# A change to a kernel

A Trainium2 kernel in raw Bass for eight cores. Each change is traced through the code before it is run; then its result is given, and at the end why.

## The inputs

From the reference program:

~~~python
kernel_name = 'mk_cond_resid_d2_seqx_r2_cf0125'
_drawn_inputs = setup_inputs
def setup_inputs(seed: int=0):
    np.random.seed(seed)
    _w = jnp.asarray
    def _rec_inputs():
        import jax
        import jax.numpy as jnp
        _rk = jax.random.key(seed)
        x = -7.109e-05 + 0.9999 * jax.random.normal(jax.random.fold_in(_rk, 1), (128, 128, 1024), jnp.float32)
        _lenS = 128 - jax.random.randint(jax.random.fold_in(_rk, 7), (128,), 0, max(1, 128 // 4) + 1, jnp.int32)
        _lenS2 = 128 - jax.random.randint(jax.random.fold_in(_rk, 8), (128,), 0, max(1, 128 // 4) + 1, jnp.int32)
        itok_B_0_7 = jax.random.randint(jax.random.fold_in(_rk, 11), (128,), 0, 8, jnp.int32)
        itok_B_0_6 = jax.random.randint(jax.random.fold_in(_rk, 12), (128,), 0, 7, jnp.int32)
        return (x, itok_B_0_7, itok_B_0_6)
    x, itok_B_0_7, itok_B_0_6 = _rec_inputs()
    def _L0_cond_setup():
        import jax, jax.numpy as jnp
        import numpy as np
        B, C, D, T, N_SUBJECTS = (128, 128, 128, 1024, 8)
        key = jax.random.key(seed)
        kx, ks, kw = jax.random.split(key, 3)
        x = jax.random.normal(kx, (B, C, T), dtype=jnp.float32)
        subjects = jax.random.randint(ks, (B,), 0, N_SUBJECTS, dtype=jnp.int64)
        weights = jax.random.normal(kw, (N_SUBJECTS, C, D), dtype=jnp.float32) * (1.0 / C ** 0.5)
        return {'x': x, 'subjects': subjects, 'weights': weights}
    _L0_cond_all = _L0_cond_setup()
    _L0_cond_in = {k: v for k, v in _L0_cond_all.items() if k in ('weights',)}
    del _L0_cond_all
    def _L1_cond_setup():
        import jax, jax.numpy as jnp
        import numpy as np
        B, T, D_IN, D_OUT = (16, 1024, 1024, 1024)
        N_ADAPTERS, RANK = (8, 16)
        key = jax.random.key(seed)
        k_x, k_w, k_a, k_b, k_s, k_idx = jax.random.split(key, 6)
        x = jax.random.normal(k_x, (B, T, D_IN), dtype=jnp.float32)
        W = jax.random.normal(k_w, (D_OUT, D_IN), dtype=jnp.float32) * (1.0 / np.sqrt(D_IN))
        A = jax.random.normal(k_a, (N_ADAPTERS, RANK, D_IN), dtype=jnp.float32) * 0.02
        Bm = jax.random.normal(k_b, (N_ADAPTERS, D_OUT, RANK), dtype=jnp.float32) * 0.02
        scalings = jnp.ones((N_ADAPTERS,), dtype=jnp.float32)
        adapter_idx = jax.random.randint(k_idx, (B,), 0, N_ADAPTERS, dtype=jnp.int32)
        return {'x': x, 'W': W, 'A': A, 'Bm': Bm, 'scalings': scalings, 'adapter_idx': adapter_idx}
    _L1_cond_all = _L1_cond_setup()
    _L1_cond_in = {k: v for k, v in _L1_cond_all.items() if k in ('W', 'A', 'Bm', 'scalings')}
    del _L1_cond_all
    return {'x': x, 'itok_B_0_7': itok_B_0_7, 'itok_B_0_6': itok_B_0_6, 'L0_cond_weights': _L0_cond_in['weights'], 'L1_cond_W': _L1_cond_in['W'], 'L1_cond_A': _L1_cond_in['A'], 'L1_cond_Bm': _L1_cond_in['Bm'], 'L1_cond_scalings': _L1_cond_in['scalings']}
def setup_inputs(seed=0):
    import zlib
    import numpy as np
    out = dict(_drawn_inputs(seed))
    spreads = {'L1_cond_scalings': (1.0, 0.2)}
    factors = {}
    for name, (base, spread) in spreads.items():
        noise = np.random.default_rng([zlib.crc32(name.encode()), seed]).standard_normal(out[name].shape)
        drawn = base * np.exp(spread * noise) if base else spread * noise
        out[name] = jnp.asarray(drawn.astype(out[name].dtype))
    for name, factor in factors.items():
        out[name] = (out[name] * factor).astype(out[name].dtype)
    return out
~~~

## The kernel

This version passes the check below. Parts that the changes do not touch are left out, as marked.

~~~python
from contextlib import ExitStack
import concourse.bass as bass
from concourse import mybir
ALU = mybir.AluOpType
ACT = mybir.ActivationFunctionType
F32 = mybir.dt.float32
F32R = mybir.dt.float32r
I32 = mybir.dt.int32
CORES = 8
# ... lines 10 to 16 stand in the diff
BLOCKS_M = ["B11", "B12", "B22", "B21"]
PRODUCTS = ["P1", "P2", "P5", "P4", "P6", "P7", "P3"]
RANKED = 4
# ... lines 20 to 22 left out
FIRST = [("P1", "B11", "b"), ("P2", "B21", "b"), ("P7", "B11", "c"), ("P4", "B21", "c"),
         ("P1", "B12", "a"), ("P2", "B22", "a"), ("P7", "B12", "b"), ("P4", "B22", "b")]
FIRST_LEFTS = ["P1", "P2", "P7", "P4"]
# ... lines 26 to 31 stand in the diff
    PAIRS, _, _, KH, C = x.shape
    HALF = wt.shape[-1]
    D = w0.shape[1]
# ... lines 35 to 50 stand in the diff
        def sb(name, shape, dt=F32, scope=ctx):
            return scope.enter_context(nc.sbuf_tensor(name, shape, dt))
        def sem(name):
# ... lines 54 to 62 stand in the diff
        left_lo = sb("left_lo", [P, LEFT_RING, KH, C], F32R)
        g_raw = sb("g_raw", [P, 2, D])
        g_now = sb("g_now", [P, 2, 2, 2, D], F32R)
        a_raw = sb("a_raw", [P, 2, KT * RANK])
# ... lines 67 to 83 stand in the diff
        ids_landed = sem("ids_landed")
        m_landed = {b: [sem(f"{b}_landed{h}") for h in range(2)] for b in BLOCKS_M}
# ... lines 86 to 106 left out
        z_done = sems("z_done", U_BLOCKS)
# ... lines 108 to 110 left out
        quad_hi_ready = [sem(f"quad_hi_ready{i}") for i in range(2)]
        quad_lo_ready = [sem(f"quad_lo_ready{i}") for i in range(2)]
        first_quad_hi_ready, first_quad_lo_ready = sem("first_quad_hi_ready"), sem("first_quad_lo_ready")
        b_hi_ready = [sem(f"b_hi_ready{s}") for s in range(2)]
        b_lo_ready = [sem(f"b_lo_ready{s}") for s in range(2)]
        r_part_saved, r_summed = sem("r_part_saved"), sem("r_summed")
        r_hi_ready = [sem(f"r_hi_ready{s}") for s in range(2)]
        r_lo_ready = [sem(f"r_lo_ready{s}") for s in range(2)]
        r_mixed = [sem(f"r_mixed{s}") for s in range(2)]
# ... lines 120 to 140 stand in the diff
            return quad_columns(i, i + 1, 2 + i)
        def x_block(name):
            return x_in[:, BLOCKS_X.index(name), :]
# ... lines 144 to 150 left out
        TABLE_OF = {"B11": "P1", "B21": "P2", "B12": "B12", "B22": "P3"}
        def wait_over(eng, name):
            for p in {"B11": ["P5"], "B12": ["P5", "P7"], "B22": ["P5", "P7", "P6"]}[name]:
                eng.wait_ge(table_hi[p], 2)
                eng.wait_ge(table_lo[p], 2)
            eng.wait_ge(t_ready["T4" if name == "B22" else "T2"], 2)
# ... lines 157 to 164 stand in the diff
            return z_out[:, m % Z_RING, :] if m < len(u_seq) - 1 else chain[:, 2, :]
        def wait_left_source(eng, n):
            g, p = seq[n]
            if g == 0:
                eng.wait_ge(x_landed["A21" if p == "P7" else LEFT[p]], 16)
            elif LEFT[p] in BLOCKS_X:
                eng.wait_ge(x_landed[LEFT[p]], 16 * (g + 1))
            else:
                eng.wait_ge(sum_ready[LEFT[p]], g)
        def wait_left_free(eng, n):
            if n >= LEFT_RING:
# ... lines 176 to 178 left out
                else:
                    eng.wait_ge(first_done, len(FIRST) - len(FIRST_LEFTS) + FIRST_LEFTS.index(p) + 1)
        def wait_table_source(eng, p, h):
            if p in TABLE_SUM:
                eng.wait_ge(t_ready[TABLE_SUM[p]], h + 1)
            elif TABLE_SOURCE[p] in m_biased:
                eng.wait_ge(m_biased[TABLE_SOURCE[p]], HK * (h + 1))
# ... lines 186 to 197 stand in the diff
            def load_x(name, g):
                if g:
                    p = {"A11": "P1", "A12": "P2", "A21": "P7", "A22": "P4"}[name]
                    sp.wait_ge(left_hi_ready[p], g)
                    sp.wait_ge(left_lo_ready[p], g)
                    if g > 1:
                        sp.wait_ge(sum_ready[{"A11": "S3", "A12": "S4", "A21": "S3", "A22": "S1"}[name]], g - 1)
                sp.dma_start(x_block(name), x[g, BLOCKS_X.index(name)].rearrange("p k c -> p (k c)")).then_inc(x_landed[name], 16)
# ... lines 206 to 208 left out
            def store_z(name, g):
                m = u_index(name, g)
                sp.wait_ge(z_copied[name], g + 1)
                sp.dma_start(out[2 * g + SAMPLE_OF[name], :, HALF_OF[name] * HALF:(HALF_OF[name] + 1) * HALF],
                             z_place(m)).then_inc(z_stored[m % Z_RING], 16)
# ... lines 214 to 217 left out
            for name in ("B21", "B12", "B22"):
# ... lines 219 to 222 left out
                if name == "B21":
                    load_x("A21", 0)
# ... lines 225 to 247 stand in the diff
        @block.gpsimd
        def _(pool):
            def gather(to, table_ap, which, b, landed, started=None):
# ... lines 251 to 270 left out
            def gather_b(s, g):
                if g:
                    pool.wait_ge(b_hi_ready[s], g)
                    pool.wait_ge(b_lo_ready[s], g)
                gather(b_raw[:, s, :], b_rows, 2, 2 * g + s, b_landed[s])
# ... lines 276 to 349 left out
            make_sum("S3", 1)
            gather_g(1)
# ... lines 352 to 361 stand in the diff
                    make_sum("S2", g + 1)
                    differ_a(g + 1)
# ... lines 364 to 367 left out
        def _(act):
            def split_left(n):
                if n < len(seq):
                    g, p = seq[n]
                    wait_left_source(act, n)
                    wait_left_free(act, n)
                    nc.scalar.copy(left_hi[:, n % LEFT_RING, :, :].rearrange("p k c -> p (k c)"), left_source(p))\
                      .then_inc(left_hi_ready[p], 1)
# ... lines 376 to 381 left out
            def save_p1(g):
# ... lines 383 to 387 left out
                nc.scalar.copy(by_piece(chain[:, 0, :]), acc_data("c")).then_inc(p1_saved, 1)
            def split_u(name, g):
                if g == 0:
                    act.wait_ge(first_done, 2 * FIRST_BLOCKS.index(name) + 2)
                    if name == "C21":
                        act.wait_ge(r_summed, 1)
# ... lines 394 to 399 stand in the diff
                    source = by_piece(chain[:, {"C21": 0, "C12": 1, "C22": 2}[name], :])
                wait_u_free(act, name, g)
                nc.scalar.copy(by_piece(u_part(name, g, 0)), source).then_inc(u_hi_ready[name], 1)
            def split_piece(c):
                wait_u_free(act, "C12", PAIRS - 1)
                act.wait_ge(c_summed["C12"], PAIRS - 1 + c)
                nc.scalar.copy(by_piece(u_part("C12", PAIRS - 1, 0))[:, c, :], by_piece(chain[:, 1, :])[:, c, :])\
                  .then_inc(u_hi_ready["C12"], 1)
            def split_quads(group, g):
                if g == 1 and group == 0:
                    act.wait_ge(first_done, 4)
                elif g > 1:
                    for p in (("P1", "P2", "P5"), ("P4",))[group]:
                        act.wait_ge(product_done[p], g - 1)
                if group == 0:
# ... lines 415 to 426 stand in the diff
                    act.wait_ge(z_done["C12" if g > 2 else "C22"], g - 1)
                nc.scalar.copy(g_now[:, g % 2, :, 0, :], g_raw[:, :, :]).then_inc(g_hi_ready, 1)
            def split_b(s, g):
# ... lines 430 to 436 stand in the diff
                        act.wait_ge(product_done["P2"], g)
                    else:
                        act.wait_ge(first_done, 2)
                    source = acc_rank("c" if g else "b")
                else:
                    act.wait_ge(r_summed, g + 1)
# ... lines 443 to 449 stand in the diff
                    act.wait_ge(z_done["C12" if s == 0 else "C21" if g > 1 else "C22"], g)
                nc.scalar.copy(stack[:, s, :], r_mix_bank(s, g)).then_inc(stack_hi_ready[s], 1)
            def copy_z(name, g):
                m = u_index(name, g)
                act.wait_ge(z_done[name], g + 1)
                if m == len(u_seq) - 1:
                    act.wait_ge(u_lo_ready["C22"], PAIRS)
                elif m >= Z_RING:
                    act.wait_ge(z_stored[m % Z_RING], 16 * (m // Z_RING))
                else:
                    wait_over(act, "B11")
                nc.scalar.copy(z_place(m), z_bank(m)).then_inc(z_copied[name], 1)
            act.dma_start(ids[:, :], tokens).then_inc(ids_landed, 16)
            def first_pair():
# ... lines 464 to 475 left out
                split_u("C11", 0)
                split_r(0, 0)
# ... lines 478 to 495 stand in the diff
                split_b(1, 0)
# ... lines 497 to 510 stand in the diff
                fill_stack(1, g - 1)
# ... lines 512 to 518 stand in the diff
            def pair(g):
                n = len(FIRST_LEFTS) + len(PRODUCTS) * (g - 1) + AHEAD
                last = g == PAIRS - 1
                if g > 1:
                    pair_start(g)
                else:
# ... lines 525 to 547 stand in the diff
            first_pair()
            for g in range(1, PAIRS):
# ... lines 550 to 556 left out
        def _(dve):
            def split_left(n):
                if n < len(seq):
                    g, p = seq[n]
                    wait_left_source(dve, n)
                    wait_left_free(dve, n)
                    dve.wait_ge(left_hi_ready[p], lefts(p, g))
                    nc.vector.tensor_tensor(left_lo[:, n % LEFT_RING, :, :].rearrange("p k c -> p (k c)"), left_source(p),
                                            left_hi[:, n % LEFT_RING, :, :].rearrange("p k c -> p (k c)"), ALU.subtract)\
                      .then_inc(left_lo_ready[p], 1)
# ... lines 567 to 570 left out
                nc.vector.tensor_tensor(m_block("B11", h), m_block("B12", h), m_block("B11", h), ALU.subtract)\
# ... lines 572 to 577 left out
            def sum_chain(name, g):
# ... lines 579 to 581 left out
                if name in ("U2", "U3"):
                    dve.wait_ge(p1_saved, g)
                    if g > 1:
                        before = {"U2": "C12", "U3": "C22"}[name]
                        dve.wait_ge(u_hi_ready[before], g)
                        dve.wait_ge(u_lo_ready[before], g)
                    else:
                        wait_over(dve, {"U2": "B12", "U3": "B22"}[name])
                else:
                    dve.wait_ge(u2_ready if name == "C12" else u3_ready, g)
                ready = {"U2": u2_ready, "U3": u3_ready}.get(name) or c_summed[name]
                nc.vector.tensor_tensor(by_piece(chain[:, to, :]), acc_data(n), by_piece(chain[:, other, :]), ALU.add)\
                  .then_inc(ready, 1)
# ... lines 595 to 602 stand in the diff
                    source = by_piece(chain[:, {"C21": 0, "C12": 1, "C22": 2}[name], :])
                nc.vector.tensor_tensor(by_piece(u_part(name, g, 1)), source, by_piece(u_part(name, g, 0)), ALU.subtract)\
# ... lines 605 to 625 stand in the diff
                    dve.wait_ge(r_summed, g)
                nc.vector.tensor_copy(r_sum[:, 0, :], acc_rank("b")).then_inc(r_part_saved, 1)
            def sum_r(g):
                if g == 0:
                    dve.wait_ge(first_done, 4)
                    nc.vector.tensor_copy(r_sum[:, 1, :], acc_rank("c")).then_inc(r_summed, 1)
# ... lines 632 to 634 left out
                dve.wait_ge(r_lo_ready[1], g)
                nc.vector.tensor_tensor(r_sum[:, 1, :], acc_rank("a"), r_sum[:, 0, :], ALU.add).then_inc(r_summed, 1)
# ... lines 637 to 649 stand in the diff
            def sum_piece(c):
                dve.wait_ge(u2_ready, PAIRS - 1)
                dve.wait_ge(product_done["P3"], PAIRS - 1 + c)
                nc.vector.tensor_tensor(last_c[:, c, :], acc_data("b")[:, c, :], last_c[:, c, :], ALU.add)\
                  .then_inc(c_summed["C12"], 1)
            def split_piece(c):
                wait_u_free(dve, "C12", PAIRS - 1)
                dve.wait_ge(u_hi_ready["C12"], PAIRS + c)
# ... lines 658 to 664 stand in the diff
            dve.wait_ge(ident_ready, 2)
            def first_pair():
# ... lines 667 to 684 left out
                split_table("P3", 0)
                split_table("P3", 1)
# ... lines 687 to 703 stand in the diff
                split_table("P6", 0)
                split_b(1, 0)
                split_table("P6", 1)
# ... lines 707 to 714 stand in the diff
                split_table("P4", 1)
                split_g(1)
            def pair_start(g):
                n = len(FIRST_LEFTS) + len(PRODUCTS) * (g - 1) + AHEAD
                sum_chain("C12", g - 1)
                fill_stack(1, g - 1)
# ... lines 721 to 727 stand in the diff
                last = g == PAIRS - 1
# ... lines 729 to 732 left out
                split_left(n + 2)
# ... lines 734 to 752 stand in the diff
                    split_g(g + 1)
# ... lines 754 to 762 left out
                    split_piece(1)
# ... lines 764 to 770 stand in the diff
        @block.tensor
        def _(pe):
            mm = nc.tensor.matmul
            def multiply_last(to, n, p):
                hi, lo = table(p)
                for b in range(2):
                    for k in range(KH):
# ... lines 778 to 784 stand in the diff
            def multiply(to, n, i, p, ranked_from, starts, made=False, before=None):
                hi, lo = table(p)
                for k in range(KH):
# ... lines 788 to 790 left out
                    if before and k == before[0]:
# ... lines 792 to 802 stand in the diff
                return done
            def first_product(q):
                p, name, n = FIRST[q]
                left, right = FIRST_LEFTS.index(p), TABLE_OF[name]
# ... lines 807 to 813 left out
                if q in (2, 3):
                    pe.wait_ge(first_quad_hi_ready, q - 1)
                    pe.wait_ge(first_quad_lo_ready, q - 1)
                if q == 6:
                    pe.wait_ge(u_lo_ready["C11"], 1)
                    pe.wait_ge(r_lo_ready[0], 1)
                ranked_from = (HK, 0, 0, 0)[q] if q < 4 else KH
                done = multiply(acc[n], left, q % 2, right, ranked_from, q % 2 == 0, made=True,
# ... lines 822 to 829 stand in the diff
                i, n = PRODUCTS.index(p), seq.index((g, p))
                pe.wait_ge(left_hi_ready[p], lefts(p, g))
                pe.wait_ge(left_lo_ready[p], lefts(p, g))
                if i < RANKED:
# ... lines 834 to 846 stand in the diff
                    else:
                        pe.wait_ge(u_lo_ready["C12"], 1)
                if p == "P7":
                    pe.wait_ge(u2_ready, g)
                if p == "P4":
                    pe.wait_ge(u3_ready, g)
                if p == "P5":
                    if g > 1:
                        pe.wait_ge(c_summed["C12"], g - 1)
                    else:
                        pe.wait_ge(u_lo_ready["C22"], 1)
                if p == "P3":
                    pe.wait_ge(c_summed["C22"], g)
                    pe.wait_ge(r_part_saved, g)
                if n == len(seq) - 1:
                    multiply_last(acc[ACCUMULATOR[p]], n, p)
                else:
                    multiply(acc[ACCUMULATOR[p]], n, i, p, 0 if i < RANKED else KH, p in ("P1", "P5", "P6"), made=g == 1)\
                        .then_inc(product_done[p], 1)
            def mix_r(s, g):
                pe.wait_ge(r_hi_ready[s], g + 1)
                pe.wait_ge(r_lo_ready[s], g + 1)
                pe.wait_ge(g_lo_ready, g + 1)
# ... lines 870 to 876 stand in the diff
                done.then_inc(r_mixed[s], 1)
            def mix_u(name, g, pieces=1):
# ... lines 879 to 885 stand in the diff
                    before_g, before = u_seq[i - 2]
                    pe.wait_ge(z_copied[before], before_g + 1)
                for c in range(pieces):
                    cols = slice(c * HALF // pieces, (c + 1) * HALF // pieces)
                    pe.wait_ge(u_hi_ready[name], g + 1 + c)
                    pe.wait_ge(u_lo_ready[name], g + 1 + c)
# ... lines 892 to 903 stand in the diff
                    mm(z_ps[:, 0, 0:P], ident[:, :], ident[:, :], start=True, stop=True)
            def first_pair():
# ... lines 906 to 911 left out
                mix_r(1, 0)
# ... lines 913 to 958 stand in the diff
def kernel(x, itok_B_0_7, itok_B_0_6, L0_cond_weights, L1_cond_W, L1_cond_A, L1_cond_Bm, L1_cond_scalings):
    import numpy as np
    import concourse.bacc as bacc
    from concourse.bass_utils import run_bass_kernel_spmd
    x, W, A, Bm = (np.asarray(a) for a in (x, L1_cond_W, L1_cond_A, L1_cond_Bm))
    w0, scalings = np.asarray(L0_cond_weights), np.asarray(L1_cond_scalings)
    subjects, adapters = np.asarray(itok_B_0_7), np.asarray(itok_B_0_6)
    NB, C, T = x.shape
    NA, RANK, _ = A.shape
    O = W.shape[0]
    per, KT = NB // CORES, T // P
    x_t = np.ascontiguousarray(x.reshape(NB // 2, 2, C, 2, KT // 2, P).transpose(0, 1, 3, 5, 4, 2)
# ... lines 971 to 980 stand in the diff
        tokens = np.concatenate([np.tile(subjects[mine], (P, 1)), np.tile(adapters[mine], (P, 1)), partition], axis=1)
        maps.append({"x": x_t[core * per // 2:(core + 1) * per // 2], "tokens": np.ascontiguousarray(tokens),
# ... lines 983 to 989 left out
~~~

## The check

Each version is built for the chip and then run in the instruction-level simulator with its race detector on. The run must end, and the outputs must be finite and agree with the reference within bounds. A version can fail by a data race, a semaphore race, a deadlock, NaN or inf, wrong values, a read of memory that it has not written, or a refusal by the build. The simulator fills memory that was never written with NaN and refuses most reads of bytes that still belong to an earlier tile. The race detector takes semaphore waits and drains, with what follows from them, as order. Queue order serves between TensorE's matmuls and transposes, except in the row-tile case below; on another engine it does not order a compute instruction's write after an earlier compute instruction's read, whatever the distance. It also counts as data races, when nothing orders them, two engines on one PSUM bank and 32-partition quadrant, reads included; two matmuls from different row tiles of one tiling mode into one bank and quadrant; and two Pool instructions in which different Q7 cores both read or both write the same 16 partitions, the cores being counted from each operand's start partition. A wait on an engine's compute instruction covers its earlier compute instructions. Most reads of SBUF or PSUM bytes last written under another tensor's name are refused, padding included.

## Change 1, to the kernel above

~~~diff
--- before.py
+++ after.py
@@ -10,7 +10,6 @@
 P = 128
 BANK = 512
 LEFT_RING = 5
-U_RING = 3
 Z_RING = 2
 WARM_UP = 14
 BLOCKS_X = ["A11", "A12", "A21", "A22"]
@@ -26,6 +25,10 @@
 FIRST_ACCUMULATOR = {"C11": "b", "C21": "c", "C12": "a", "C22": "b"}
 FIRST_BLOCKS = ["C11", "C21", "C12", "C22"]
 U_BLOCKS = ["C11", "C22", "C21", "C12"]
+U_HOMES = ["C11", "C12", "C21"]
+MIXED_FIRST = ["C11", "C12", "C21", "C22"]
+MIXED = ["C22", "C21", "C11", "C12"]
+MIXED_LAST = ["C11", "C22", "C21", "C12"]
 SAMPLE_OF = {"C11": 0, "C12": 0, "C21": 1, "C22": 1}
 HALF_OF = {"C11": 1, "C12": 0, "C21": 1, "C22": 0}
 def cond_resid_kernel(nc, x, tokens, w0, wt, a_rows, b_rows, out):
@@ -35,16 +38,16 @@
     NB = 2 * PAIRS
     KT = 2 * KH
     RANK = a_rows.shape[1] // KT
-    QUAD = 2 * RANK
     O = 2 * HALF
     PIECE = HALF // 2
-    COPIES = P // QUAD
-    SPARE = QUAD + PIECE
+    COPIES = P // RANK
+    QUARTER = 2 * RANK
+    SPARE = RANK + PIECE
     AHEAD = LEFT_RING - 1
     HK = KH // 2
-    assert PAIRS > 2 and C == D == P and HALF == BANK and COPIES == 4 and SPARE + P <= BANK and KH == 4
+    assert PAIRS > 2 and C == D == P and HALF == BANK and QUARTER == 32 and SPARE + P <= BANK and KH == 4
     seq = [(g, p) for g in range(PAIRS) for p in (ORDER if g else FIRST_LEFTS)]
-    u_seq = [(g, c) for g in range(PAIRS) for c in (U_BLOCKS if g else FIRST_BLOCKS)]
+    u_seq = [(g, c) for g in range(PAIRS) for c in (MIXED_LAST if g == PAIRS - 1 else MIXED if g else MIXED_FIRST)]
     def lefts(p, g):
         return g + (p in FIRST_LEFTS)
     with ExitStack() as ctx:
@@ -54,9 +57,8 @@
             return ctx.enter_context(nc.semaphore(name))
         def sems(name, keys):
             return {k: sem(f"{name}_{k}") for k in keys}
-        m_quad = sb("m_quad", [P, RANKED, KH, QUAD + HALF], F32R)
-        m_hi = sb("m_hi", [P, len(PRODUCTS) - RANKED, KH, HALF], F32R)
-        m_lo = sb("m_lo", [P, len(PRODUCTS), KH, HALF], F32R)
+        m_quad = sb("m_quad", [P, 2, RANKED, KH, RANK + HALF], F32R)
+        m_plain = sb("m_plain", [P, 2, len(PRODUCTS) - RANKED, KH, HALF], F32R)
         x_in = sb("x_in", [P, len(BLOCKS_X), KH * C])
         s_sum = sb("s_sum", [P, 2, KH * C])
         left_hi = sb("left_hi", [P, LEFT_RING, KH, C], F32R)
@@ -67,17 +69,17 @@
         ident = sb("ident", [P, P])
         ids = sb("ids", [P, 2 * NB + 2], I32)
         rows = sb("rows", [P, 3, NB], I32)
-        r_hi = sb("r_hi", [P, COPIES, QUAD], F32R)
-        r_lo = sb("r_lo", [P, COPIES, QUAD], F32R)
-        r_sum = sb("r_sum", [P, 2, QUAD])
+        r_hi = sb("r_hi", [P, COPIES, RANK], F32R)
+        r_lo = sb("r_lo", [P, COPIES, RANK], F32R)
+        r_sum = sb("r_sum", [P, 2, RANK])
         stack = sb("stack", [P, 2, P], F32R)
-        u_first = sb("u_first", [P, 2, HALF], F32R)
-        b_raw = sb("b_raw", [P, 2, O + 1])
-        b_now = sb("b_now", [P, 2, O], F32R)
+        u_three = sb("u_three", [P, len(U_HOMES), 2, HALF], F32R)
+        b_raw = sb("b_raw", [P, 2, HALF + 2])
+        b_now = sb("b_now", [P, 2, HALF], F32R)
         with ExitStack() as prep:
             m_raw = sb("m_raw", [P, len(BLOCKS_M), KH, HALF], F32, prep)
         z_out = sb("z_out", [P, Z_RING, HALF])
-        u_rest = sb("u_rest", [P, U_RING - 1, 2, HALF], F32R)
+        u_fourth = sb("u_fourth", [P, 2, HALF], F32R)
         chain = sb("chain", [P, 3, HALF])
         acc = {n: ctx.enter_context(nc.psum_tensor(f"acc_{n}", [P, 2, BANK], F32)) for n in "abc"}
         z_ps = ctx.enter_context(nc.psum_tensor("z_ps", [P, 2, BANK], F32))
@@ -120,21 +122,23 @@
         stack_hi_ready = [sem(f"stack_hi_ready{s}") for s in range(2)]
         stack_lo_ready = [sem(f"stack_lo_ready{s}") for s in range(2)]
         def acc_data(n):
-            return acc[n][:, :, QUAD:QUAD + PIECE]
+            return acc[n][:, :, RANK:RANK + PIECE]
         def by_piece(ap):
             return ap.rearrange("p (b c) -> p b c", b=2)
         def acc_rank(n):
-            return acc[n][:, 0, 0:QUAD]
+            return acc[n][:, 0, 0:RANK]
         def r_mix_bank(s, g):
             return acc["ca"[s]][:, 0, SPARE:SPARE + P] if g else z_ps[:, s, 0:P]
         def table(p):
             i = PRODUCTS.index("P4" if p == "B12" else p)
-            hi = m_quad[:, i, :, QUAD:QUAD + HALF] if i < RANKED else m_hi[:, i - RANKED, :, :]
-            return hi, m_lo[:, i, :, :]
+            if i < RANKED:
+                return [m_quad[:, part, i, :, RANK:RANK + HALF] for part in range(2)]
+            return [m_plain[:, part, i - RANKED, :, :] for part in range(2)]
         def quad_columns(first, last, start):
             flat = a_raw[:, :, :].rearrange("p s (k r) -> p (s k) r", r=RANK)
             n = (last - first) * KH
-            return m_quad[:, first:last, :, 0:QUAD].rearrange("p o k r -> p (o k) r"), flat[:, start * KH:start * KH + n, :]
+            hi, lo = [m_quad[:, part, first:last, :, 0:RANK].rearrange("p o k r -> p (o k) r") for part in range(2)]
+            return hi, lo, flat[:, start * KH:start * KH + n, :]
         def quads(group):
             return quad_columns(0, 3, 0) if group == 0 else quad_columns(3, 4, 3)
         def first_quads(i):
@@ -157,8 +161,7 @@
         def u_index(name, g):
             return u_seq.index((g, name))
         def u_part(name, g, part):
-            i = u_index(name, g) % U_RING
-            return u_first[:, part, :] if i == 0 else u_rest[:, i - 1, part, :]
+            return u_three[:, U_HOMES.index(name), part, :] if name in U_HOMES else u_fourth[:, part, :]
         def z_bank(m):
             return z_ps[:, m % 2, :] if m < len(u_seq) - 1 else acc["c"][:, 1, :]
         def z_place(m):
@@ -186,12 +189,10 @@
             else:
                 eng.wait_ge(m_landed[TABLE_SOURCE[p]][h], 16)
         def wait_u_free(eng, name, g):
-            i = u_index(name, g)
-            if i >= U_RING:
-                before_g, before = u_seq[i - U_RING]
-                eng.wait_ge(z_done[before], before_g + 1)
-            elif i:
-                wait_over(eng, ("B11", "B12")[i - 1])
+            if g:
+                eng.wait_ge(z_done[name], g)
+            elif name not in U_HOMES:
+                wait_over(eng, "B11")
         block = ctx.enter_context(nc.Block())
         @block.sync
         def _(sp):
@@ -225,23 +226,26 @@
                     load_x("A22", 0)
             for name in ("A11", "A21", "A22", "A12"):
                 load_x(name, 1)
+            load_x("A11", 2)
             store_z("C11", 0)
-            load_x("A11", 2)
-            store_z("C21", 0)
             store_z("C12", 0)
             load_x("A21", 2)
+            store_z("C21", 0)
+            store_z("C22", 0)
             load_x("A12", 2)
-            store_z("C22", 0)
             load_x("A22", 2)
-            store_z("C11", 1)
             for g in range(2, PAIRS):
+                for name in MIXED[:2]:
+                    store_z(name, g - 1)
                 if g + 1 < PAIRS:
-                    for name in ("A11", "A21", "A12", "A22"):
+                    for name in ("A11", "A21"):
                         load_x(name, g + 1)
-                for name in U_BLOCKS[1:]:
+                for name in MIXED[2:]:
                     store_z(name, g - 1)
-                store_z("C11", g)
-            for name in U_BLOCKS[1:]:
+                if g + 1 < PAIRS:
+                    for name in ("A12", "A22"):
+                        load_x(name, g + 1)
+            for name in MIXED_LAST:
                 store_z(name, PAIRS - 1)
             for i in range(Z_RING):
                 sp.wait_ge(z_stored[i], 16 * (len(U_BLOCKS) * PAIRS // Z_RING))
@@ -352,10 +356,10 @@
             make_sum("S4", 1)
             bias_g(1)
             for g in range(1, PAIRS):
-                gather_b(0, g)
+                gather_b(1, g)
                 if g + 1 < PAIRS:
                     gather_a(g + 1)
-                gather_b(1, g)
+                gather_b(0, g)
                 if g + 1 < PAIRS:
                     gather_g(g + 1)
                     make_sum("S1", g + 1)
@@ -394,6 +398,7 @@
                     source = acc_data(FIRST_ACCUMULATOR[name] if g == 0 else "c")
                 elif name == "C11":
                     act.wait_ge(product_done["P2"], g)
+                    act.wait_ge(r_lo_ready[0], g + 1)
                     source = acc_data("c")
                 else:
                     act.wait_ge(c_summed[name], g)
@@ -415,12 +420,12 @@
                     act.wait_ge(a_landed, 32 * (g + 1))
                 else:
                     act.wait_ge(a_differed, g)
-                cols, raw = quads(group)
-                nc.scalar.copy(cols[:, :, RANK:QUAD], raw).then_inc(quad_hi_ready[group], 1)
+                hi, _, raw = quads(group)
+                nc.scalar.copy(hi, raw).then_inc(quad_hi_ready[group], 1)
             def split_first_quads(i):
                 act.wait_ge(first_done, i + 1)
-                cols, raw = first_quads(i)
-                nc.scalar.copy(cols[:, :, RANK:QUAD], raw).then_inc(first_quad_hi_ready, 1)
+                hi, _, raw = first_quads(i)
+                nc.scalar.copy(hi, raw).then_inc(first_quad_hi_ready, 1)
             def split_g(g):
                 act.wait_ge(g_biased, g + 1)
                 if g >= 2:
@@ -430,7 +435,8 @@
                 act.wait_ge(b_landed[s], 16 * (g + 1))
                 if g:
                     act.wait_ge(z_done["C12" if s == 0 else "C21" if g > 1 else "C22"], g)
-                nc.scalar.activation(b_now[:, s, :], b_raw[:, s, 0:O], ACT.Copy, scale=b_raw[:, s, O:O + 1]).then_inc(b_hi_ready[s], 1)
+                nc.scalar.activation(b_now[:, s, :], b_raw[:, s, 0:HALF], ACT.Copy, scale=b_raw[:, s, HALF + 1:HALF + 2])\
+                  .then_inc(b_hi_ready[s], 1)
             def split_r(s, g):
                 if s == 0:
                     if g:
@@ -443,7 +449,7 @@
                     source = r_sum[:, 1, :]
                 if g + s:
                     act.wait_ge(r_mixed[1 - s], g + s)
-                nc.scalar.copy(r_hi[:, :, :], source.unsqueeze(1).to_broadcast([P, COPIES, QUAD])).then_inc(r_hi_ready[s], 1)
+                nc.scalar.copy(r_hi[:, :, :], source.unsqueeze(1).to_broadcast([P, COPIES, RANK])).then_inc(r_hi_ready[s], 1)
             def fill_stack(s, g):
                 act.wait_ge(r_mixed[s], g + 1)
                 if g:
@@ -478,18 +484,19 @@
                 split_table("P3")
                 fill_stack(0, 0)
                 split_r(1, 0)
+                split_u("C21", 0)
                 split_table("P5")
                 split_b(0, 0)
                 fill_stack(1, 0)
+                split_u("C12", 0)
                 split_table("P7")
-                split_u("C21", 0)
                 split_left(4)
                 split_quads(0, 1)
                 split_table("P6")
                 split_u("C22", 0)
-                split_u("C12", 0)
+                split_left(5)
                 copy_z("C11", 0)
-                split_left(5)
+                copy_z("C12", 0)
             def second_pair_start():
                 split_left(6)
                 save_p1(1)
@@ -497,14 +504,13 @@
                 split_left(7)
                 split_left(8)
                 split_quads(1, 1)
-                copy_z("C21", 0)
+                split_r(0, 1)
                 split_u("C11", 1)
-                split_r(0, 1)
-                copy_z("C12", 0)
                 split_left(9)
                 split_table("P4")
+                copy_z("C21", 0)
+                copy_z("C22", 0)
                 split_g(1)
-                copy_z("C22", 0)
             def pair_start(g):
                 n = len(FIRST_LEFTS) + len(PRODUCTS) * (g - 1) + AHEAD
                 save_p1(g)
@@ -512,7 +518,6 @@
                 split_u("C12", g - 1)
                 split_left(n)
                 split_left(n + 1)
-                split_u("C11", g)
                 split_r(0, g)
                 copy_z("C22", g - 1)
                 copy_z("C21", g - 1)
@@ -525,23 +530,24 @@
                     second_pair_start()
                 split_left(n + 2)
                 split_left(n + 3)
-                split_b(0, g)
-                if last:
-                    split_b(1, g)
-                if g > 1:
-                    copy_z("C12", g - 1)
+                split_b(1, g)
                 if not last:
                     split_quads(0, g + 1)
                 split_left(n + 4)
+                if g > 1:
+                    copy_z("C11", g - 1)
+                    copy_z("C12", g - 1)
+                    split_u("C11", g)
+                split_b(0, g)
                 fill_stack(0, g)
                 split_u("C22", g)
                 split_left(n + 5)
                 if not last:
                     split_g(g + 1)
-                    split_b(1, g)
+                else:
+                    copy_z("C11", g)
                 split_u("C21", g)
                 split_r(1, g)
-                copy_z("C11", g)
                 split_left(n + 6)
                 if not last:
                     split_quads(1, g + 1)
@@ -595,8 +601,8 @@
             def split_u(name, g):
                 wait_u_free(dve, name, g)
                 dve.wait_ge(u_hi_ready[name], g + 1)
-                if name == "C11":
-                    dve.wait_ge(r_hi_ready[0], g + 1)
+                if name == "C11" and g == 0:
+                    dve.wait_ge(r_hi_ready[0], 1)
                 if g == 0 or name == "C11":
                     source = acc_data(FIRST_ACCUMULATOR[name] if g == 0 else "c")
                 else:
@@ -605,21 +611,20 @@
                   .then_inc(u_lo_ready[name], 1)
             def split_quads(group, g):
                 dve.wait_ge(quad_hi_ready[group], g + 1 - group)
-                cols, raw = quads(group)
-                nc.vector.tensor_tensor(cols[:, :, 0:RANK], raw, cols[:, :, RANK:QUAD], ALU.subtract).then_inc(quad_lo_ready[group], 1)
+                hi, lo, raw = quads(group)
+                nc.vector.tensor_tensor(lo, raw, hi, ALU.subtract).then_inc(quad_lo_ready[group], 1)
             def split_first_quads(i):
                 dve.wait_ge(first_quad_hi_ready, i + 1)
-                cols, raw = first_quads(i)
-                nc.vector.tensor_tensor(cols[:, :, 0:RANK], raw, cols[:, :, RANK:QUAD], ALU.subtract).then_inc(first_quad_lo_ready, 1)
+                hi, lo, raw = first_quads(i)
+                nc.vector.tensor_tensor(lo, raw, hi, ALU.subtract).then_inc(first_quad_lo_ready, 1)
             def split_g(g):
                 dve.wait_ge(g_hi_ready, g + 1)
                 nc.vector.tensor_tensor(g_now[:, g % 2, :, 1, :], g_raw[:, :, :], g_now[:, g % 2, :, 0, :], ALU.subtract)\
                   .then_inc(g_lo_ready, 1)
             def split_b(s, g):
                 dve.wait_ge(b_hi_ready[s], g + 1)
-                low = b_now[P // 2:P, s, :]
-                nc.vector.scalar_tensor_tensor(low, b_raw[P // 2:P, s, 0:O], b_raw[P // 2:P, s, O:O + 1], low, ALU.mult, ALU.subtract)\
-                  .then_inc(b_lo_ready[s], 1)
+                nc.vector.scalar_tensor_tensor(b_now[:, s, :], b_raw[:, s, 0:HALF], b_raw[:, s, HALF:HALF + 1], b_now[:, s, :],
+                                               ALU.mult, ALU.subtract).then_inc(b_lo_ready[s], 1)
             def save_r_part(g):
                 dve.wait_ge(product_done["P5"], g)
                 if g > 1:
@@ -637,13 +642,13 @@
             def split_r(s, g):
                 dve.wait_ge(r_hi_ready[s], g + 1)
                 source = acc_rank("c" if g else "b") if s == 0 else r_sum[:, 1, :]
-                nc.vector.tensor_tensor(r_lo[:, :, :], source.unsqueeze(1).to_broadcast([P, COPIES, QUAD]), r_hi[:, :, :],
+                nc.vector.tensor_tensor(r_lo[:, :, :], source.unsqueeze(1).to_broadcast([P, COPIES, RANK]), r_hi[:, :, :],
                                         ALU.subtract).then_inc(r_lo_ready[s], 1)
             def fill_stack(s, g):
                 dve.wait_ge(stack_hi_ready[s], g + 1)
-                for q in range(1, COPIES, 2):
-                    part = stack[q * QUAD:(q + 1) * QUAD, s, :]
-                    nc.vector.tensor_tensor(part, r_mix_bank(s, g)[q * QUAD:(q + 1) * QUAD, :], part, ALU.subtract)\
+                for q in range(QUARTER, P, 2 * QUARTER):
+                    part = stack[q:q + QUARTER, s, :]
+                    nc.vector.tensor_tensor(part, r_mix_bank(s, g)[q:q + QUARTER, :], part, ALU.subtract)\
                       .then_inc(stack_lo_ready[s], 1)
             last_c, last_hi, last_lo = [by_piece(t) for t in (
                 chain[:, 1, :], u_part("C12", PAIRS - 1, 0), u_part("C12", PAIRS - 1, 1))]
@@ -658,7 +663,7 @@
                 nc.vector.tensor_tensor(last_lo[:, c, :], last_c[:, c, :], last_hi[:, c, :], ALU.subtract)\
                   .then_inc(u_lo_ready["C12"], 1)
             dve.wait_ge(ids_landed, 16)
-            for i, (token, stride, part) in enumerate(((0, P, 0), (1, P, 0), (1, RANK, 1))):
+            for i, (token, stride, part) in enumerate(((0, P, 0), (1, P, 0), (1, 4 * RANK, 1))):
                 nc.vector.scalar_tensor_tensor(rows[:, i, :], ids[:, token * NB:(token + 1) * NB], stride,
                                                ids[:, 2 * NB + part:2 * NB + part + 1].to_broadcast([P, NB]), ALU.mult, ALU.add)\
                   .then_inc(rows_ready, 1)
@@ -687,17 +692,17 @@
                 sum_r(0)
                 fill_stack(0, 0)
                 split_r(1, 0)
+                split_u("C21", 0)
                 split_table("P5", 0)
                 split_table("P5", 1)
                 split_b(0, 0)
                 fill_stack(1, 0)
+                split_u("C12", 0)
                 split_table("P7", 0)
-                split_u("C21", 0)
                 split_left(4)
                 split_quads(0, 1)
                 split_table("P7", 1)
                 split_u("C22", 0)
-                split_u("C12", 0)
                 split_left(5)
             def second_pair_start():
                 split_left(6)
@@ -707,8 +712,8 @@
                 split_left(7)
                 split_left(8)
                 split_quads(1, 1)
+                split_r(0, 1)
                 split_u("C11", 1)
-                split_r(0, 1)
                 sum_chain("U2", 1)
                 split_left(9)
                 split_table("P4", 0)
@@ -721,7 +726,6 @@
                 split_u("C12", g - 1)
                 split_left(n)
                 split_left(n + 1)
-                split_u("C11", g)
                 split_r(0, g)
             def pair(g):
                 n = len(FIRST_LEFTS) + len(PRODUCTS) * (g - 1) + AHEAD
@@ -734,19 +738,17 @@
                 if g > 1:
                     sum_chain("U2", g)
                 split_left(n + 3)
+                split_b(1, g)
                 save_r_part(g)
+                if not last:
+                    split_quads(0, g + 1)
+                split_left(n + 4)
                 if g > 1:
-                    split_b(0, g)
+                    split_u("C11", g)
+                split_b(0, g)
                 sum_chain("U3", g)
                 sum_chain("C22", g)
-                if g == 1:
-                    split_b(0, g)
-                if not last:
-                    split_quads(0, g + 1)
                 fill_stack(0, g)
-                split_left(n + 4)
-                if last:
-                    split_b(1, g)
                 split_u("C22", g)
                 split_left(n + 5)
                 if not last:
@@ -764,7 +766,6 @@
                 else:
                     split_left(n + 6)
                     split_quads(1, g + 1)
-                    split_b(1, g)
             first_pair()
             for g in range(1, PAIRS):
                 pair(g)
@@ -778,7 +779,7 @@
                         if b and k == KH - 1:
                             mix_r(1, PAIRS - 1)
                         for part, side in ((left_hi, hi), (left_hi, lo), (left_lo, hi)):
-                            done = mm(to[:, b, QUAD:QUAD + PIECE], part[:, n % LEFT_RING, k, :],
+                            done = mm(to[:, b, RANK:RANK + PIECE], part[:, n % LEFT_RING, k, :],
                                       side[:, k, b * PIECE:(b + 1) * PIECE], start=False,
                                       stop=k == KH - 1 and part is left_lo, skip_group_check=True)
                     done.then_inc(product_done[p], 1)
@@ -792,11 +793,10 @@
                         before[1]()
                     for part, side in ((left_hi, hi), (left_hi, lo), (left_lo, hi)):
                         for b in range(2):
-                            if k >= ranked_from and b == 0 and side is hi:
-                                at = slice(0 if part is left_hi else RANK, QUAD + PIECE)
-                                cols, rhs = to[:, 0, at], m_quad[:, i, k, at]
+                            if k >= ranked_from and b == 0:
+                                cols, rhs = to[:, 0, 0:RANK + PIECE], m_quad[:, int(side is lo), i, k, 0:RANK + PIECE]
                             else:
-                                cols, rhs = to[:, b, QUAD:QUAD + PIECE], side[:, k, b * PIECE:(b + 1) * PIECE]
+                                cols, rhs = to[:, b, RANK:RANK + PIECE], side[:, k, b * PIECE:(b + 1) * PIECE]
                             done = mm(cols, part[:, n % LEFT_RING, k, :], rhs,
                                       start=starts and k == 0 and part is left_hi and side is hi,
                                       stop=k == KH - 1 and part is left_lo, skip_group_check=True)
@@ -822,8 +822,8 @@
                                 before=(HK, wait_quads) if q == 0 else None)
                 if q == 0:
                     for k in range(HK):
-                        for part, at in ((left_hi, slice(0, QUAD)), (left_lo, slice(RANK, QUAD))):
-                            done = mm(acc[n][:, 0, at], part[:, left, k, :], m_quad[:, 0, k, at], start=False,
+                        for part, side in ((left_hi, 0), (left_hi, 1), (left_lo, 0)):
+                            done = mm(acc_rank(n), part[:, left, k, :], m_quad[:, side, 0, k, 0:RANK], start=False,
                                       stop=k == HK - 1, skip_group_check=True)
                 done.then_inc(first_done, 1)
             def product(p, g):
@@ -834,13 +834,13 @@
                     pe.wait_ge(quad_hi_ready[i // 3], g + 1 - i // 3)
                     pe.wait_ge(quad_lo_ready[i // 3], g + 1 - i // 3)
                 if p == "P1":
-                    pe.wait_ge(stack_lo_ready[0], COPIES // 2 * g)
+                    pe.wait_ge(stack_lo_ready[0], 2 * g)
                     pe.wait_ge(u_lo_ready["C11" if g > 1 else "C21"], g)
                     pe.wait_ge(r_lo_ready[0] if g > 1 else r_summed, g)
                 if p == "P2":
                     pe.wait_ge(p1_saved, g)
                 if p == "P6":
-                    pe.wait_ge(stack_lo_ready[1], COPIES // 2 * g)
+                    pe.wait_ge(stack_lo_ready[1], 2 * g)
                     pe.wait_ge(r_summed, g)
                     if g > 1:
                         pe.wait_ge(c_summed["C21"], g - 1)
@@ -870,7 +870,7 @@
                 if g:
                     pe.wait_ge(*((u_lo_ready["C11"], g + 1) if s == 0 else (c_summed["C21"], g)))
                 if g:
-                    pe.wait_ge(stack_lo_ready[s], COPIES // 2 * g)
+                    pe.wait_ge(stack_lo_ready[s], 2 * g)
                 for part, half in ((r_hi, 0), (r_hi, 1), (r_lo, 0)):
                     done = mm(r_mix_bank(s, g), part[:, :, :].rearrange("p q r -> p (q r)"), g_now[:, g % 2, s, half, :],
                               start=(g, half) == (0, 0) and part is r_hi, stop=part is r_lo, skip_group_check=True)
@@ -879,7 +879,7 @@
                 s, i = SAMPLE_OF[name], u_index(name, g)
                 pe.wait_ge(g_lo_ready, g + 1)
                 if i < 2:
-                    pe.wait_ge(stack_lo_ready[i], COPIES // 2)
+                    pe.wait_ge(stack_lo_ready[i], 2)
                 elif i == len(u_seq) - 1:
                     pe.wait_ge(u_lo_ready["C11"], PAIRS)
                 else:
@@ -892,12 +892,14 @@
                     for half, part in ((0, 0), (0, 1), (1, 0)):
                         mm(z_bank(i)[:, cols], g_now[:, g % 2, s, half, :], u_part(name, g, part)[:, cols],
                            start=(c, half, part) == (0, 0, 0), stop=False, skip_group_check=True)
-            def add_rank(name, g):
-                s, bank, h = SAMPLE_OF[name], z_bank(u_index(name, g)), HALF_OF[name]
-                pe.wait_ge(stack_lo_ready[s], COPIES // 2 * (g + 1))
-                pe.wait_ge(b_lo_ready[s], g + 1)
-                mm(bank, stack[:, s, :], b_now[:, s, h * HALF:(h + 1) * HALF], start=False, stop=True,
-                   skip_group_check=True).then_inc(z_done[name], 1)
+            def add_rank(names, g):
+                for name in names:
+                    s, bank = SAMPLE_OF[name], z_bank(u_index(name, g))
+                    rows_of = slice(HALF_OF[name] * P // 2, (HALF_OF[name] + 1) * P // 2)
+                    pe.wait_ge(stack_lo_ready[s], 2 * (g + 1))
+                    pe.wait_ge(b_lo_ready[s], g + 1)
+                    mm(bank, stack[rows_of, s, :], b_now[rows_of, s, :], start=False, stop=True,
+                       skip_group_check=True).then_inc(z_done[name], 1)
             def open_clock():
                 pe.wait_ge(ident_ready, 2)
                 for _ in range(WARM_UP):
@@ -913,46 +915,38 @@
                 mix_u("C11", 0)
                 first_product(6)
                 first_product(7)
-                add_rank("C11", 0)
+                mix_u("C12", 0)
+                add_rank(["C11", "C12"], 0)
             def pair(g):
+                last = g == PAIRS - 1
                 product("P1", g)
                 if g > 1:
                     mix_r(1, g - 1)
-                    mix_u("C22", g - 1)
-                else:
-                    mix_u("C21", 0)
-                    mix_u("C12", 0)
                 product("P2", g)
-                if g > 1:
-                    add_rank("C22", g - 1)
-                    mix_u("C21", g - 1)
-                    add_rank("C21", g - 1)
-                else:
-                    add_rank("C21", 0)
-                    add_rank("C12", 0)
+                batch = MIXED[:2] if g > 1 else MIXED_FIRST[2:]
+                for name in batch:
+                    mix_u(name, g - 1)
+                add_rank(batch, g - 1)
                 product("P6", g)
-                if g == 1:
-                    mix_u("C22", 0)
-                    add_rank("C22", 0)
                 product("P5", g)
                 if g > 1:
-                    mix_u("C12", g - 1)
-                    add_rank("C12", g - 1)
+                    for name in MIXED[2:]:
+                        mix_u(name, g - 1)
+                    add_rank(MIXED[2:], g - 1)
                 product("P7", g)
                 mix_r(0, g)
-                mix_u("C11", g)
+                if last:
+                    mix_u("C11", g)
                 product("P4", g)
-                add_rank("C11", g)
-                if g + 1 < PAIRS:
-                    product("P3", g)
-                else:
+                if last:
+                    add_rank(["C11"], g)
                     mix_u("C22", g)
-                    product("P3", g)
+                product("P3", g)
+                if last:
                     mix_u("C21", g)
-                    for name in U_BLOCKS[1:3]:
-                        add_rank(name, g)
+                    add_rank(["C22", "C21"], g)
                     mix_u("C12", g, pieces=2)
-                    add_rank("C12", g)
+                    add_rank(["C12"], g)
             first_pair()
             for g in range(1, PAIRS):
                 pair(g)
@@ -971,10 +965,14 @@
                                .reshape(NB // 2, 4, P, KT // 2, C))
     wt = np.ascontiguousarray(W.reshape(2, O // 2, 2, KT // 2, P).transpose(2, 0, 4, 3, 1)[:, ::-1])
     a_rows = np.ascontiguousarray(A.reshape(NA, RANK, KT, P).transpose(0, 3, 2, 1).reshape(NA * P, KT * RANK))
-    b_rows = np.ascontiguousarray(np.concatenate(
-        [Bm.transpose(0, 2, 1).reshape(NA * RANK, O), np.repeat(scalings, RANK)[:, None]], axis=1))
+    b_rows = np.zeros((NA, 2, 2, RANK, O // 2 + 2), Bm.dtype)
+    b_rows[..., :O // 2] = Bm.reshape(NA, 2, 1, O // 2, RANK).transpose(0, 1, 2, 4, 3)
+    b_rows[..., O // 2] = scalings[:, None, None, None]
+    b_rows[:, :, 1, :, O // 2 + 1] = scalings[:, None, None]
+    b_rows = b_rows.reshape(NA * 4 * RANK, O // 2 + 2)
     w_rows = np.ascontiguousarray(w0.reshape(-1, w0.shape[-1]))
-    partition = np.stack([np.arange(P), np.tile(np.arange(RANK), P // RANK)], axis=1).astype(np.int32)
+    lanes = np.arange(P)
+    partition = np.stack([lanes, lanes // (P // 2) * (2 * RANK) + lanes % (2 * RANK)], axis=1).astype(np.int32)
     maps = []
     for core in range(CORES):
         mine = slice(core * per, (core + 1) * per)
~~~

### Trace

1. Hunks in order.
- Constants: `U_RING` goes. `U_HOMES`, `MIXED_FIRST`, `MIXED` and `MIXED_LAST` arrive. `QUAD` becomes `RANK` (16), so `COPIES` is 8 and `SPARE` is 272. `u_seq` gets a new order.
- SBUF: `m_quad`/`m_plain` by part, `u_three`/`u_fourth`, narrower `b_raw`, `b_now`, `r_sum`.
- Accumulator columns, `table`, `quad_columns`, `u_part`, `wait_u_free`.
- SP: order of loads and stores. Pool: `gather_b(1, g)` now comes first.
- ACT: `split_u` gains a wait on `r_lo_ready[0]`; `split_b` scales by column `HALF + 1`; `copy_z`, `split_u`, `split_b` and `split_r` move.
- DVE: the matching moves, `split_b` over all partitions, `fill_stack` by quarters.
- PE: rank columns in all three passes, `add_rank` with 64 rows, mixes in batches.
- Host: `b_rows` with 64 rows per adapter and a new `partition`.

2. Space. `m_quad`+`m_hi`+`m_lo` was 34816+24576+57344 = 116736 bytes. The new pair is 67584+49152 = 116736. `u_three` adds 8192, `b_raw` drops 4088, `b_now` 4096 and `r_sum` 128. There is no growth before `prep`.

3. Overlay on `m_raw` (blocks of 8 KiB: B11, B12, B22, B21). `z_out` takes 0–4 KiB, `u_fourth` 4–8 (B11), `chain` 8–14 (B12). `u_fourth` is guarded by `wait_over(eng, "B11")`. `chain[:, 1]` is guarded by B12 and `chain[:, 2]` by B22, whose list contains P5 and P7 as well. `chain[:, 0]` stays inside B12; the guard in `save_p1` is left out.

4. Are the rank values still right? Host row = adapter·64 + half·32 + v·16 + r, and lane l reads l//64·32 + l%32. ACT scales by column `HALF + 1`, which is 0 for v=0 and the scaling for v=1. DVE then leaves `b*scale - b_now`, so v=0 holds the rounded full value and v=1 the remainder. Stack rows 32–63 and 96–127 become remainders. Each half of 64 rows therefore covers hi·hi, hi·lo, lo·hi and lo·lo. `HALF_OF` picks rows 0:64 or 64:128, matching the host's split of O. The values hold.

5. Accumulator bits. In `first_product(0)` the start at k=0 covers columns 16:272 and clears the whole bank. Columns 0:16 are overwritten at k=2 and then accumulated, including the extra loop over k<2. The Trainium skill's PSUM page states this: `first_mm` clears the bank's bits, and a later write overwrites where the bit is clear. `side is lo` selects part 1 of `m_quad`, consistent with `table`.

6. Row tiles: could the 64-row `add_rank` collide? Batch C11 (rows 64:128), C12 (rows 0:64) uses `z_bank` 0 and 1. C22 (rows 0:64) and C21 (rows 64:128) in `MIXED` are u indices 4 and 5, again banks 0 and 1. Reuse of a bank passes `z_copied[before]`. A 128-row mix and a 64-row add are not two tiles of one mode. The last block uses `acc["c"]` bank 1. No pair from one mode meets in one bank without a wait.

7. ACT and DVE on `acc["c"]`: `split_r(0, g)` is followed by `split_u("C11", g)`. ACT waits `r_lo_ready[0], g + 1`, so the DVE read of `acc_rank("c")` is finished. DVE's `split_u` waits `u_hi_ready`. For g=0 the wait `r_hi_ready[0], 1` remains. PE's `mix_r(0, g)` waits `u_lo_ready["C11"], g + 1`. Bank access is ordered.

8. Reuse of `b_now` and `stack`: sample 0 always ends its batch with C12, sample 1 with C22 in pair 0 and C21 afterwards. The retained waits `"C12" if s == 0 else "C21" if g > 1 else "C22"` name exactly those. `split_g` with C22 for g=2 and C12 later names the last mix of pair g-2.

9. SP against ACT for pairs 0 and 1. SP: A11(2), store C11, C12, A21(2), store C21, C22, A12(2), A22(2). ACT copies C11 and C12 at the end of `first_pair`, and C21 and C22 inside `second_pair_start`, before `split_left(n + 2)`. A21(2) waits on the P7 left of pair 1, which is also split before `copy_z("C21", 0)`. These trips advance.

10. SP against ACT for g=2, a middle trip. SP issues in order:
 - `store_z` of C22 and C21, pair 1;
 - `load_x("A11", 3)`, `load_x("A21", 3)`;
 - `store_z("C11", 1)`, which waits `z_copied["C11"]` ≥ 2;
 - `store_z("C12", 1)`;
 - only then `load_x("A12", 3)` and `load_x("A22", 3)`.

 ACT in pair 2 has n = 4 + 7·1 + 4 = 15. `pair_start(2)` copies C22 and C21 of pair 1, which releases SP's first stores. ACT then runs `split_left(17)`, `split_left(18)`, `split_b(1, 2)`, `split_quads(0, 3)`, `split_left(19)`, and only afterwards `copy_z("C11", 1)`.

 Which left is 19? Pair 3 starts in `seq` at 4 + 14 = 18, so 19 is the second product of pair 3. The line defining `ORDER` is left out. PE consumes `product("P1", g)`, then `product("P2", g)`, then P6, P5, P7, P4, P3, and the ring is filled four ahead, so the second is P2. `load_x` pairs `"A12": "P2"`, so its source is A12.

 `wait_left_source` then executes `eng.wait_ge(x_landed[LEFT[p]], 16 * (g + 1))`, that is `x_landed["A12"]` ≥ 64. Loads of A12 issued so far are g=0, 1 and 2, giving 48. The fourth stands behind `store_z("C11", 1)` on SP.

11. Is there another way out of the cycle? `z_copied["C11"]` reaches 2 only in ACT's `copy_z("C11", 1)`, whose single call for that pair is in `pair(2)` after `split_left(n + 4)`. `x_landed["A12"]` is raised only by SP's `load_x`. ACT waits for SP's load, and SP waits for ACT's copy; each stream issues in program order. If the hidden second entry were instead P6 or P5, whose left is a sum built on A21 and A22, A22(3) stands behind the same stores. The old SP order loaded all four blocks before the remaining stores, so the split of the loads is what closes the cycle.

12. DVE stops too: its own `split_left(n + 4)` waits for the same `x_landed["A12"]`, before `split_u("C11", 2)`. PE passes P5(2) and the batch C11/C12 of pair 1, then P7(2), and stops in `mix_r(0, 2)` at `u_lo_ready["C11"]` ≥ 3. Nothing outside the cycle supplies the missing counts.

13. Weighing. Values, space, overlay, bank order and buffer reuse hold in the printed lines. The SP/ACT cycle at pair 2 depends only on program order, so it occurs on every schedule; PAIRS is 8, so g=2 is reached with `g + 1 < PAIRS`. One unseen piece is `ORDER`, fixed closely by PE's order. The forecast is a deadlock: ACT at `split_left(19)` on `x_landed["A12"]`, SP at `store_z("C11", 1)` on `z_copied["C11"]`.

Verdict before the run: it deadlocks (chance of passing: 5 in 100).

### Result

The version deadlocked.

~~~text
DeadlockException: Deadlock detected!
simulate(): machine quiescent with 5 timeline(s) still parked — deadlock:
  Core 0: SP waits for ACT, ACT waits for SP.
  Core 0: SP is stuck at I-114 (DMACopy, kernel.py:213): z_copied_C11 (Sem188) is 1 and must be >= 2. ACT I-879 (TensorCopy, kernel.py:467) would add 1, but comes 3 instructions after I-875, where ACT is stuck; 6 more instructions would add to it.
  Core 0: ACT is stuck at I-875 (EventSemaphore, just before kernel.py:378): x_landed_A12 (Sem110) is 48 and must be >= 64. SP I-120 (DMACopy, kernel.py:206) would add 16, but comes 3 instructions after I-114, where SP is stuck; 4 more instructions would add to it.
  Core 0: DVE is stuck at I-1559 (EventSemaphore, just before kernel.py:570): x_landed_A12 (Sem110) is 48 and must be >= 64. SP I-120 (DMACopy, kernel.py:206) would add 16, but comes 3 instructions after I-114, where SP is stuck; 4 more instructions would add to it.
  Core 0: PL is stuck at I-427 (EventSemaphore, just before kernel.py:313): x_landed_A22 (Sem112) is 48 and must be >= 64. SP I-124 (DMACopy, kernel.py:206) would add 16, but comes 5 instructions after I-114, where SP is stuck; 4 more instructions would add to it.
  Core 0: PE is stuck at I-2787 (EventSemaphore, just before kernel.py:875): u_lo_ready_C11 (Sem180) is 2 and must be >= 3. DVE I-1563 (TensorTensor, kernel.py:610) would add 1, but comes 3 instructions after I-1559, where DVE is stuck; 5 more instructions would add to it.
~~~

## Trying a fix

Steps 10 and 11 found this cycle: SP at `store_z("C11", 1)` has `z_copied_C11` 1 of 2, ACT at `split_left(19)` has `x_landed_A12` 48 of 64. A repair can issue A12's load before that store; moving A22 too also frees Pool's wait for `x_landed_A22`, 48 of 64.

~~~diff
--- before.py
+++ after.py
@@ -239,11 +239,8 @@
                     store_z(name, g - 1)
                 if g + 1 < PAIRS:
-                    for name in ("A11", "A21"):
+                    for name in ("A11", "A21", "A12", "A22"):
                         load_x(name, g + 1)
                 for name in MIXED[2:]:
                     store_z(name, g - 1)
-                if g + 1 < PAIRS:
-                    for name in ("A12", "A22"):
-                        load_x(name, g + 1)
             for name in MIXED_LAST:
                 store_z(name, PAIRS - 1)
~~~

The moved loads wait only for the P2 and P4 lefts and sums S4 and S1 of pair g, all supplied before ACT reaches `split_left(n + 4)`. ACT then reaches `copy_z("C11", g - 1)`, whose `z_out` slot was freed by the store of C22. Buffers, load guards and semaphore totals stay the same. The remaining risk is a fault from pair 2 onward that the deadlock hid, chiefly in the last pair's separate order or in left-out Pool lines; the printed waits there agree. Chance of passing: 84 in 100.

The patched version passed the check.

The passing run confirms that the cycle is gone and that no fault behind it shows; the patched version was not run on a chip. The patch cures the fault. It gives up the split of the loads: stores of C11 and C12 now stand behind the A12 and A22 loads. The forecast's timing of S4 and S1 rests partly on left-out Pool lines. Moving only A12 ahead would also break the printed cycle, untried.

## Why change 1 failed

Each engine's waits stand in its own stream, and nothing else supplies the counts. An SP load must therefore not stand behind a store whose copy ACT makes only after consuming that load. The kernel before the change loaded all four blocks at the head of its loop, ahead of the remaining stores.

A chip would hang too; the Trainium skill's page on debugging hangs names unsatisfiable semaphore waits as a cause. No chip run is shown.

The trace in hindsight. The forecast was right, and by the real cause. Step 10 decided it, and steps 11 and 12 complete it; all three hold.

Steps 9 to 11 rested on the left-out `ORDER`; the message's A12 wait confirms the second-entry inference in step 10. The alternative in step 11, P6 or P5 with sums built on A21 and A22, was a guess and is not needed. The result also shows Pool stopped on A22, which the trace did not list. The pass of the patched version, which leaves the other hunks as they were, agrees with the closings of steps 2 to 8 under the simulator.

To carry over. When loads and stores on one queue are reordered, or the consumer's copies move, check for each store's wait whether the engine that satisfies it first needs, directly or through another engine, a load issued after that store. Check the first trips, a steady trip and the last one.
